# A change to a kernel

A Trainium2 kernel in Tile. Each change is traced through the code before it is run; then its result is given, and at the end why.

## The inputs

From the reference program:

~~~python
kernel_name = 'mk_decoder_postln_d1_seqx_r4_8301c0'
~~~

The reference program's inputs, by name, type and shape:

~~~text
x: float32 [2, 1024, 256]
ctx_1024: float32 [2, 77, 256]
mask_SxS2_bf1: bool [1024, 77]
L0_attn_w_qkv: float32 [256, 768]
L0_attn_w_proj: float32 [256, 256]
L0_xattn_Wq: float32 [256, 256]
L0_xattn_bq: float32 [256]
L0_xattn_Wk: float32 [256, 256]
L0_xattn_bk: float32 [256]
L0_xattn_Wv: float32 [256, 256]
L0_xattn_bv: float32 [256]
L0_xattn_Wo: float32 [256, 256]
L0_xattn_bo: float32 [256]
L0_ffn_w1_w: float32 [1024, 256]
L0_ffn_w1_s: float32 [1024]
L0_ffn_w2_w: float32 [1024, 256]
L0_ffn_w2_s: float32 [1024]
L0_ffn_h1_w: float32 [1024, 1024]
L0_ffn_h1_s: float32 [1024]
L0_ffn_h2_w: float32 [1024, 1024]
L0_ffn_h2_s: float32 [1024]
L0_ffn_w3_w: float32 [256, 1024]
L0_ffn_w3_s: float32 [256]
~~~

## The kernel

This version passes the check below.

~~~python
from contextlib import ExitStack, contextmanager
from types import SimpleNamespace
import concourse.bass as bass
import concourse.tile as tile
from concourse import mybir
from concourse._compat import with_exitstack
from concourse.masks import make_causal_mask, make_identity
F32 = mybir.dt.float32
BF16 = mybir.dt.bfloat16
U8 = mybir.dt.uint8
U16 = mybir.dt.uint16
I32 = mybir.dt.int32
AF = mybir.ActivationFunctionType
ALU = mybir.AluOpType
AX = mybir.AxisListType
PSUM = bass.MemoryType.PSUM
P = 128
B, T, C, L = 2, 1024, 256, 77
H, D = 16, 16
NG = 4
DV = D + 1
NT = T // P
KC = C // P
FF = 1024
FC = FF // P
KT = 4
KB = KT * P
CHUNKS = ((0, 0, 2), (0, 2, 2), (1, 0, 4), (0, 4, 4), (1, 4, 4))
SLICE = 1024
N12, NH, N3 = FC // 2, FC, 2
NEG = -3.0e38
EPS = 1e-5
@with_exitstack
def kernel_body(ctx: ExitStack, tc: tile.TileContext, a: dict, out: bass.AP):
    nc = tc.nc
    def pool(name, bufs=1, side="left", **kw):
        return ctx.enter_context(tc.tile_pool(name=name, bufs=bufs, side=side, **kw))
    const = pool("const")
    xpool = pool("x")
    wself = pool("wself")
    wcross = pool("wcross")
    keys = pool("keys")
    queries = pool("queries")
    pl = SimpleNamespace()
    @contextmanager
    def part():
        with ExitStack() as mine:
            for name, bufs in (("small", 4), ("work", 2), ("probs", 2)):
                setattr(pl, name, mine.enter_context(tc.tile_pool(name=name, bufs=bufs)))
            for name, bufs in (("ps_u", 1), ("ps_o", 1), ("ps_f", 3)):
                setattr(pl, name, mine.enter_context(tc.tile_pool(name=name, bufs=bufs, space=PSUM)))
            yield mine
    def behind(ins, other, reason):
        tc.add_manual_dep(
            ins,
            other.name,
            mybir.DependencyInfo(mybir.DependencyClass.NoSync, mybir.DependencyReason.DATA),
            reason=reason,
        )
    class Engine:
        strict = False
        def __init__(self, engine):
            self.engine, self.last = engine, None
        def __getattr__(self, name):
            def emit(*args, **kw):
                ins = getattr(self.engine, name)(*args, **kw).ins
                if self.strict and self.last is not None:
                    behind(ins, self.last, "the order of the program")
                self.last = ins
                return ins
            return emit
    pe, dve, act = (Engine(e) for e in (nc.tensor, nc.vector, nc.scalar))
    matmul, filling = pe.matmul, pe.matmul
    @contextmanager
    def in_order():
        for e in (pe, dve, act):
            e.last = None
        Engine.strict = True
        yield
        Engine.strict = False
    def tiled(calls):
        first = None
        for args, kw in calls:
            if first is None or Engine.strict:
                first = matmul(*args, **kw)
                continue
            with tc.high_priority():
                behind(matmul(*args, **kw), first, "one set")
    def bank(name="pm"):
        return pl.ps_f.tile([P, 512], F32, tag="f", name=name)
    def scores_bank(name="su"):
        return [pl.ps_u.tile([P, 2, 512], F32, tag=f"u{i}", name=name) for i in range(2)]
    ident = const.tile([P, P], F32, name="ident")
    make_identity(nc, ident)
    ident_h = const.tile([P, P], BF16, name="ident_h")
    make_identity(nc, ident_h)
    causal = const.tile([P, P], BF16, name="causal")
    make_causal_mask(nc, causal, mask_val=NEG)
    minus_half = const.tile([P, 4], F32, name="minus_half")
    nc.gpsimd.memset(minus_half, -0.5)
    residual = [xpool.tile([P, C], F32, name=f"x_{i}", tag=f"x_{i}") for i in range(3 * KT)]
    xs = {}
    for n, (b, t0, nt) in enumerate(CHUNKS):
        for i in range(nt):
            xs[b, t0 + i] = residual[(0, 2, 4, 8, 0)[n] + i]
    def load_x(b, t):
        nc.sync.dma_start(xs[b, t], a["x"][b, t * P : (t + 1) * P, :])
    load_x(0, 0)
    wqkv = wself.tile([P, KC, 3 * C], F32, name="wqkv")
    nc.scalar.dma_start(wqkv, a["w_qkv"].rearrange("(k p) n -> p k n", p=P))
    rope = wself.tile([P, 2, NT, 2, D], F32, name="rope")
    nc.sync.dma_start(rope, a["rope"])
    for t in range(1, KT):
        load_x(0, t)
    wproj = wself.tile([P, KC, C], F32, name="wproj")
    nc.sync.dma_start(wproj, a["w_proj"].rearrange("(k p) n -> p k n", p=P))
    qk_pads = []
    for i in range(2):
        pad = wself.tile([P, 2, H, 32], F32, name=f"qk_pad{i}")
        nc.gpsimd.memset(pad, 0.0)
        nc.gpsimd.memset(pad[:, 1, :, D : D + 1], -1.0)
        qk_pads.append(pad)
    m_pad, mx_pad = (wself.tile([P, H, 32], F32, name=name) for name in ("m_pad", "mx_pad"))
    for pad in (m_pad, mx_pad):
        nc.gpsimd.memset(pad, 0.0)
    wq = wcross.tile([P, KC, NG, P], F32, name="wq")
    wo = wcross.tile([P, KC, C], F32, name="wo")
    bq = wcross.tile([P, NG], F32, name="bq")
    bk = wcross.tile([P, NG], F32, name="bk")
    bo = wcross.tile([1, C], F32, name="bo")
    ones = wcross.tile([1, P], F32, name="ones")
    nc.gpsimd.memset(ones, 1.0)
    maskq = wcross.tile([P, NT, L], BF16, name="maskq")
    maskk = wcross.tile([P, T], BF16, name="maskk")
    nc.gpsimd.memset(maskk, NEG)
    sc = wcross.tile([P, 4, FC], F32, name="sc")
    s3 = wcross.tile([P, C], F32, name="s3")
    kx = [wcross.tile([P, NG, P], F32, name=f"kx_{b}") for b in range(B)]
    vx = [wcross.tile([P, H * DV + 16], F32, name=f"vx_{b}") for b in range(B)]
    def values_of(v, h):
        return v[..., h * DV : h * DV + 32]
    def heads_of(v):
        return v[..., : H * DV].rearrange("p (h d) -> p h d", h=H)
    def cross_keys():
        with ExitStack() as first:
            wkv = first.enter_context(tc.tile_pool(name="wkv", bufs=1))
            ctx_sb = wkv.tile([L, B, C], F32, name="ctx_sb")
            nc.sync.dma_start(ctx_sb, a["ctx"].rearrange("b l c -> l b c"))
            wk = wkv.tile([P, KC, NG, P], F32, name="wk")
            nc.sync.dma_start(wk, a["wkT"].rearrange("(k p) (g n) -> p k g n", p=P, g=NG))
            wv = wkv.tile([P, KC, C], F32, name="wv")
            nc.sync.dma_start(wv, a["wvT"].rearrange("(k p) n -> p k n", p=P))
            bv = wkv.tile([1, C], F32, name="bv")
            for w, name in ((bk, "bk"), (bv, "bv"), (bq, "bq"), (bo, "bo")):
                nc.sync.dma_start(w, a[name])
            mask_u8 = wkv.tile([P, NT, L], U8, name="mask_u8")
            nc.sync.dma_start(mask_u8, a["mask"].rearrange("(t p) l -> p t l", p=P))
            maskT_u8 = wkv.tile([L, T], U8, name="maskT_u8")
            nc.sync.dma_start(maskT_u8, a["maskT"])
            nc.sync.dma_start(wq, a["wqT"].rearrange("(k p) (g n) -> p k g n", p=P, g=NG))
            nc.sync.dma_start(wo, a["woT"].rearrange("(k p) n -> p k n", p=P))
            dve.tensor_scalar(maskq, mask_u8, 1.0, -NEG, ALU.subtract, ALU.mult)
            dve.tensor_scalar(maskk[:L], maskT_u8, 1.0, -NEG, ALU.subtract, ALU.mult)
            dve.tensor_scalar(bq, bq, 0.25, None, ALU.mult)
            for b in range(B):
                ct = wkv.tile([P, KC, L], F32, name=f"ctxT_{b}")
                pt = bank("pt")
                for k in range(KC):
                    pe.transpose(pt[:, k * L : (k + 1) * L], ctx_sb[:, b, k * P : (k + 1) * P], ident[:L, :L])
                dve.tensor_copy(ct, pt[:, : KC * L].rearrange("p (k l) -> p k l", k=KC))
                yield 1
                nc.gpsimd.memset(kx[b], 0.0)
                pm = bank()
                for g in range(NG):
                    for k in range(KC):
                        matmul(
                            pm[:, g * P : g * P + L], wk[:, k, g, :], ct[:, k, :], start=(k == 0), stop=(k == KC - 1)
                        )
                for g in range(NG):
                    act.activation(kx[b][:, g, :L], pm[:, g * P : g * P + L], AF.Identity, bias=bk[:, g : g + 1])
                yield 1
                nc.gpsimd.memset(vx[b], 1.0)
                pm = bank()
                for k in range(KC):
                    matmul(pm[:L, :C], ct[:, k, :], wv[:, k, :], start=(k == 0), stop=False)
                matmul(pm[:L, :C], ones[:, :L], bv, start=False, stop=True)
                act.copy(heads_of(vx[b])[:L, :, :D], pm[:L, :C].rearrange("p (h d) -> p h d", h=H))
                yield 1
    def add_residual(xt, ps, mv):
        dve.tensor_tensor(xt, ps, xt, ALU.add)
        stats = pl.small.tile([P, 6], F32, tag="stats", name="stats")
        dve.bn_stats(stats, xt)
        dve.bn_aggr(mv, stats)
    def normalize(tiles, mv):
        rstd = pl.small.tile([P, len(tiles)], F32, tag="rstd", name="rstd")
        nc.gpsimd.tensor_scalar(rstd, mv[:, :, 1], EPS, None, ALU.add)
        nc.gpsimd.tensor_tensor(rstd, rstd, minus_half[:, : len(tiles)], ALU.pow)
        for i, xt in enumerate(tiles):
            dve.tensor_scalar(xt, xt, mv[:, i, 0:1], rstd[:, i : i + 1], ALU.subtract, ALU.mult)
    def transposed_tokens(b, t0, n, name="xTc"):
        xT = pl.work.tile([P, KC, n * P], F32, tag=name, name=name, bufs=1)
        for k in range(KC):
            pt = bank("pt")
            for i in range(n):
                pe.transpose(pt[:, i * P : (i + 1) * P], xs[b, t0 + i][:, k * P : (k + 1) * P], ident)
            dve.tensor_copy(xT[:, k, :], pt[:, : n * P])
            yield 0.12 * n
        return xT
    def skewed(n, *stages):
        for t in range(n + len(stages) - 1):
            for s, stage in enumerate(stages):
                if 0 <= t - s < n:
                    yield stage(t - s)
    def turned_maxima(pad):
        pt = bank("pt")
        for g in range(NG):
            pe.transpose(pt[:, g * P : (g + 1) * P], pad[:, 4 * g : 4 * g + 4, :].rearrange("p h d -> p (h d)"), ident)
        return pt
    def add_maxima(pt, q, cols):
        dve.tensor_tensor(q[:, :, cols], pt.rearrange("p (g n) -> p g n", g=NG), q[:, :, cols], ALU.add)
    def finish(b, t0, n, osb, w, bias):
        ys, yTs = {}, {}
        mv = pl.small.tile([P, n, 2], F32, tag="mv", name="mv")
        def divided(i):
            pt = bank("pt")
            for g in range(NG):
                pe.transpose(pt[:, g * P : (g + 1) * P], osb[:, g, i * P : (i + 1) * P], ident)
            pov = pt.rearrange("p (h d) -> p h d", h=H)
            rec = pl.small.tile([P, H, 1], F32, tag="rec", name="rec")
            dve.reciprocal(rec, pov[:, :, D : D + 1])
            ys[i] = pl.work.tile([P, C], F32, tag="y", name="y")
            dve.tensor_tensor(
                ys[i].rearrange("p (h d) -> p h d", h=H), pov[:, :, :D], rec.to_broadcast([P, H, D]), ALU.mult
            )
            return 0.5
        def turned(i):
            pt = bank("pt")
            for k in range(KC):
                pe.transpose(pt[:, k * P : (k + 1) * P], ys[i][:, k * P : (k + 1) * P], ident)
            yTs[i] = pl.work.tile([P, KC, P], F32, tag="yT", name="yT")
            act.copy(yTs[i], pt[:, : KC * P].rearrange("p (k n) -> p k n", k=KC))
            return 0.4
        def projected(i):
            pm = bank()
            for k in range(KC):
                matmul(pm[:, :C], yTs[i][:, k, :], w[:, k, :], start=(k == 0), stop=(bias is None and k == KC - 1))
            if bias is not None:
                matmul(pm[:, :C], ones, bias, start=False, stop=True)
            add_residual(xs[b, t0 + i], pm[:, :C], mv[:, i, :])
            return 0.4
        yield from skewed(n, divided, turned, projected)
        normalize([xs[b, t0 + i] for i in range(n)], mv)
        yield 3
    kTs = [keys.tile([P, NG, KB], F32, name=f"kT{i}") for i in range(3)]
    vs = [keys.tile([P, KT, H * DV + 16], F32, name=f"v{i}") for i in range(3)]
    for t in vs:
        nc.gpsimd.memset(t, 1.0)
    kT, v = ({(0, 0): t[0], (1, 0): t[1], (0, 1): t[2], (1, 1): t[2]} for t in (kTs, vs))
    qs = [queries.tile([P, NG, KB], F32, name=f"q{i}") for i in range(2)]
    turn = [0]
    def sooner_first():
        x = turn[0]
        return 2 * x, 2 * x + 1, 2 - 2 * x, 3 - 2 * x
    def exponentials(su, cols):
        n = cols.stop - cols.start
        halves = [pl.probs.tile([P, 2, n], F32, tag=f"pr{i}", name=f"pr{i}") for i in range(2)]
        turn[0] = 1 - turn[0]
        x, y = turn[0], 1 - turn[0]
        dve.tensor_copy(halves[y], su[y][:, :, cols])
        act.activation(halves[x], su[x][:, :, cols], AF.Exp)
        act.activation(halves[y], halves[y], AF.Exp)
        return halves
    def largest(to, su, groups, r):
        first, other = (t[:, :, : groups * r].rearrange("p j (g r) -> p j g r", g=groups) for t in su)
        if starving[0]:
            aside = pl.probs.tile([P, 2, KB], F32, tag="pr1", name="aside")[:, :, : groups * r]
            aside = aside.rearrange("p j (g r) -> p j g r", g=groups)
            act.copy(aside, other)
            other = aside
        dve.tensor_reduce(to[:, :2], first, AX.X, ALU.max)
        dve.tensor_reduce(to[:, 2:], other, AX.X, ALU.max)
    starving = [True]
    phase = [""]
    def project(b, t0, n, q):
        kb = t0 // KT
        half = D // 2
        xTs = {}
        def turned_tokens(i):
            pt = bank("pt")
            for k in range(KC):
                pe.transpose(pt[:, k * P : (k + 1) * P], xs[b, t0 + i][:, k * P : (k + 1) * P], ident)
            xTs[i] = pl.work.tile([P, KC, P], F32, tag="xT", name="xT")
            act.copy(xTs[i], pt[:, : KC * P].rearrange("p (k n) -> p k n", k=KC))
            return 0.3
        def queries_and_keys(i):
            t, pad = t0 + i, qk_pads[i % 2]
            pq = bank("pq")
            for k in range(KC):
                matmul(pq, xTs[i][:, k, :], wqkv[:, k, : 2 * C], start=(k == 0), stop=(k == KC - 1))
            qk4 = pq.rearrange("p (s h d) -> p s h d", s=2, h=H)
            turned = pl.work.tile([P, 2, H, D], F32, tag="turned", name="turned", bufs=1)
            for lo, hi in ((0, half), (half, 0)):
                dve.tensor_tensor(
                    turned[:, :, :, lo : lo + half],
                    qk4[:, :, :, hi : hi + half],
                    rope[:, 1, t, :, lo : lo + half].unsqueeze(2).to_broadcast([P, 2, H, half]),
                    ALU.mult,
                )
            dve.tensor_tensor(
                pad[:, :, :, :D], qk4, rope[:, 0, t].unsqueeze(2).to_broadcast([P, 2, H, D]), ALU.mult
            )
            add = nc.gpsimd if b or t0 else dve
            add.tensor_tensor(pad[:, :, :, :D], pad[:, :, :, :D], turned, ALU.add)
            return 0.3
        def its_values(i):
            pv = bank("pv")
            for k in range(KC):
                matmul(pv[:, :C], xTs[i][:, k, :], wqkv[:, k, 2 * C :], start=(k == 0), stop=(k == KC - 1))
            act.copy(heads_of(v[b, kb][:, (t0 + i) % KT])[:, :, :D], pv[:, :C].rearrange("p (h d) -> p h d", h=H))
            return 0.3
        def padded(s):
            def of_tile(i):
                pt = bank("pt")
                for g in range(NG):
                    pe.transpose(
                        pt[:, g * P : (g + 1) * P],
                        qk_pads[i % 2][:, s, 4 * g : 4 * g + 4, :].rearrange("p h d -> p (h d)"),
                        ident,
                    )
                pt = pt.rearrange("p (g n) -> p g n", g=NG)
                if s:
                    at = (t0 + i) % KT
                    act.copy(kT[b, kb][:, :, at * P : (at + 1) * P], pt)
                else:
                    dve.tensor_copy(q[:, :, i * P : (i + 1) * P], pt)
                return 0.3
            return of_tile
        def both(*stages):
            return lambda i: sum(stage(i) for stage in stages)
        yield from skewed(n, turned_tokens, both(queries_and_keys, its_values), both(padded(0), padded(1)))
    def spans_of(t):
        kb, i = divmod(t, KT)
        spans = [(kk, 0, KB) for kk in range(kb)]
        if i:
            spans.append((kb, 0, i * P))
        return spans + [(kb, i * P, (i + 1) * P)]
    def maxima(b, t0, n, q):
        late = None
        for i in range(n):
            cols = slice(i * P, (i + 1) * P)
            spans = spans_of(t0 + i)
            part = pl.small.tile([P, len(spans), NG, 4], F32, tag="part", name="part")
            for m, (kk, c0, c1) in enumerate(spans):
                diagonal = m == len(spans) - 1
                r = c1 - c0
                gs = 512 // r
                for g0 in range(0, NG, gs):
                    gm = min(gs, NG - g0)
                    su = scores_bank()
                    calls = []
                    if diagonal:
                        for j in range(4):
                            to = su[j // 2][:, j % 2, :].rearrange("p (g n) -> p g n", g=NG)
                            mask = causal.unsqueeze(1).to_broadcast([P, NG, P])
                            calls.append(((to, ident_h, mask), dict(start=True, stop=False)))
                    for gi in range(gm):
                        for j in range(4):
                            rows = slice(32 * j, 32 * j + 32)
                            calls.append(
                                (
                                    (
                                        su[j // 2][:, j % 2, gi * r : (gi + 1) * r],
                                        q[rows, g0 + gi, cols],
                                        kT[b, kk][rows, g0 + gi, c0:c1],
                                    ),
                                    dict(start=not diagonal, stop=(not diagonal or gi == gm - 1)),
                                )
                            )
                    tiled(calls)
                    turned = turned_maxima(m_pad) if late else None
                    largest(part[:, m, g0 : g0 + gm, :].rearrange("p g j -> p j g"), su, gm, r)
                    if late:
                        add_maxima(turned, q, late)
                        late = None
                    phase[0] = "maxima"
                    yield (1.6 if starving[0] else 2.6) * gm * r / KB
            dve.tensor_reduce(m_pad[:, :, D], part.rearrange("p n g j -> p (g j) n"), AX.X, ALU.max)
            late = cols
            phase[0] = "maxima"
            yield 0.3 if i < n - 1 else 1.6
        add_maxima(turned_maxima(m_pad), q, late)
        yield 1.2
    def weights_and_values(n, steps, q, fill):
        late, po = None, [None]
        def weigh(g, first, last, pr, heads, q0):
            if first:
                po[0] = pl.ps_o.tile([P, n * P], F32, tag="o", name="po")
            tiled(
                ((po[0][32 * j : 32 * j + 32, q0:], heads(j), pr[j // 2][:, j % 2]), dict(start=first, stop=last))
                for j in range(4)
            )
            if last:
                dve.tensor_copy(q[:, g, :], po[0])
        for m, (g, first, last, scores, weights, heads, q0) in enumerate(steps):
            su = scores_bank()
            tiled(scores(su))
            pr = weights(su)
            if late:
                weigh(*late)
            late = (g, first, last, pr, heads, q0)
            phase[0] = "values"
            yield m % 2 * 2 * fill
        weigh(*late)
        phase[0] = ""
        yield 0.8
    def values(b, t0, n, q):
        nk = t0 + n
        def step(g, k):
            q0 = max(0, k - t0) * P
            at = k % KT
            def scores(su):
                for j in sooner_first():
                    rows = slice(32 * j, 32 * j + 32)
                    key = kT[b, k // KT][rows, g, at * P : (at + 1) * P]
                    yield (su[j // 2][:, j % 2, q0 : n * P], key, q[rows, g, q0:]), dict(start=True, stop=True)
            def weights(su):
                pr = exponentials(su, slice(q0, n * P))
                if k >= t0:
                    for half in (pr[turn[0]], pr[1 - turn[0]]):
                        nc.gpsimd.affine_select(
                            out=half[:, :, :P],
                            in_=half[:, :, :P],
                            compare_op=ALU.is_ge,
                            fill=0.0,
                            base=0,
                            pattern=[[0, 2], [1, P]],
                            channel_multiplier=-1,
                        )
                return pr
            def heads(j):
                return values_of(v[b, k // KT][:, at], 4 * g + j)
            return g, k == 0, k == nk - 1, scores, weights, heads, q0
        yield from weights_and_values(n, [step(g, k) for g in range(NG) for k in range(nk)], q, 0.43)
    def cross(b, t0, n, qx):
        x1T = yield from transposed_tokens(b, t0, n)
        for g in range(NG):
            pm = bank()
            for k in range(KC):
                matmul(pm[:, : n * P], wq[:, k, g, :], x1T[:, k, :], start=(k == 0), stop=(k == KC - 1))
            act.activation(qx[:, g, :], pm[:, : n * P], AF.Identity, bias=bq[:, g : g + 1], scale=0.25)
            yield 0.2
        late = None
        for i in range(n):
            cols = slice(i * P, (i + 1) * P)
            su = scores_bank()
            calls = []
            for j in range(4):
                to = su[j // 2][:, j % 2, : NG * L].rearrange("p (g l) -> p g l", g=NG)
                mask = maskq[:, t0 + i, :].unsqueeze(1).to_broadcast([P, NG, L])
                calls.append(((to, ident_h, mask), dict(start=True, stop=False)))
            for g in range(NG):
                for j in range(4):
                    rows = slice(32 * j, 32 * j + 32)
                    calls.append(
                        (
                            (su[j // 2][:, j % 2, g * L : (g + 1) * L], qx[rows, g, cols], kx[b][rows, g, :L]),
                            dict(start=False, stop=(g == NG - 1)),
                        )
                    )
            tiled(calls)
            turned = turned_maxima(mx_pad) if late else None
            top = pl.small.tile([P, NG, 4], F32, tag="top", name="top")
            largest(top.rearrange("p g j -> p j g"), su, NG, L)
            if late:
                add_maxima(turned, qx, late)
            dve.tensor_scalar(mx_pad[:, :, D], top.rearrange("p g j -> p (g j)"), NEG / 3, None, ALU.max)
            late = cols
            phase[0] = "maxima"
            yield 1.6
        add_maxima(turned_maxima(mx_pad), qx, late)
        yield 0.8
        def step(g):
            def scores(su):
                mask = maskk[:, t0 * P : (t0 + n) * P]
                for j in sooner_first():
                    yield (su[j // 2][:, j % 2, : n * P], ident_h, mask), dict(start=True, stop=False)
                for j in sooner_first():
                    rows = slice(32 * j, 32 * j + 32)
                    yield (su[j // 2][:, j % 2, : n * P], kx[b][rows, g, :], qx[rows, g, :]), dict(start=False, stop=True)
            def weights(su):
                return exponentials(su, slice(0, n * P))
            return g, True, True, scores, weights, lambda j: values_of(vx[b], 4 * g + j), 0
        yield from weights_and_values(n, [step(g) for g in range(NG)], qx, 0.4)
        yield from finish(b, t0, n, qx, wo, bo)
    def slices_of(w, dtype):
        for i in range(N12 + 2 * NH + N3):
            t = pl.wffn.tile([P, SLICE], dtype, tag="wf", name="wf")
            nc.sync.dma_start(t, w[i])
            yield t
    def gated(pg, pu, hid, f):
        gate = pl.acts.tile(list(pg.shape), F32, tag="gate", name="gate", bufs=2)
        act.activation(gate, pg, AF.Silu, scale=sc[:, 0, f : f + 1])
        dve.scalar_tensor_tensor(hid[:, f, :], pu, sc[:, 1, f : f + 1], gate, ALU.mult, ALU.mult)
    deferred = []
    def later(steps, do):
        if not attending[0]:
            do()
            return
        deferred.append([steps, do])
    def stepped():
        for entry in deferred:
            entry[0] -= 1
        extra = 0.0
        while deferred and deferred[0][0] <= 0:
            extra += deferred.pop(0)[1]() or 0.0
        return extra
    attending = [False]
    def evicted(pf, nxt, s, f):
        if phase[0] == "maxima":
            act.activation(nxt[:, f, :], pf, AF.Identity, scale=sc[:, s, f : f + 1])
        else:
            dve.tensor_scalar(nxt[:, f, :], pf, sc[:, s, f : f + 1], None, ALU.mult)
    def hidden(pf, nxt, s, f, alone):
        if alone:
            act.activation(nxt[:, f, :], pf, AF.Gelu, scale=sc[:, s, f : f + 1])
            return
        dve.tensor_scalar(nxt[:, f, :], pf, sc[:, s, f : f + 1], None, ALU.mult)
        if f % 4 == 3:
            act.activation(nxt[:, f - 3 : f + 1, :], nxt[:, f - 3 : f + 1, :], AF.Gelu)
    def summed(pf, xt, mv):
        o = pl.acts.tile([P, C], F32, tag="o", name="o")
        dve.tensor_tensor(o, pf[:, :C], s3, ALU.mult)
        add_residual(xt, o, mv)
    def written(b, t0, n, mv):
        normalize([xs[b, t0 + i] for i in range(n)], mv)
        for i in range(n):
            nc.sync.dma_start(out[b, (t0 + i) * P : (t0 + i + 1) * P, :], xs[b, t0 + i])
        written_out.add((b, t0))
    def feed_forward(b, t0, n, alone):
        slices = slices_of(a["wf"], F32)
        x2T = yield from transposed_tokens(b, t0, n)
        hid = pl.acts.tile([P, FC, n * P], F32, tag="hid", name="hid")
        for f in range(FC):
            if f % 2 == 0:
                w = next(slices).rearrange("p (f s k n) -> p f s k n", f=2, s=2, k=KC)
            pg, pu = (bank(name)[:, : n * P] for name in ("pg", "pu"))
            for s, ps in ((0, pg), (1, pu)):
                for k in range(KC):
                    filling(ps, w[:, f % 2, s, k, :], x2T[:, k, :], start=(k == 0), stop=(k == KC - 1))
                if s:
                    gated(pg, pu, hid, f)
                yield 0.43 * n
        for s in (2, 3):
            nxt = pl.acts.tile([P, FC, n * P], F32, tag="hid" if s == 3 else "mid", name="nxt")
            for f in range(FC):
                w = next(slices).rearrange("p (k n) -> p k n", k=FC)
                pf = bank("pf")[:, : n * P]
                for k in range(FC):
                    filling(pf, w[:, k, :], hid[:, k, :], start=(k == 0), stop=(k == FC - 1))
                    if k % 2:
                        yield 0.43 * n
                hidden(pf, nxt, s, f, alone)
            hid = nxt
        w3 = [next(slices).rearrange("p (k n) -> p k n", n=C) for _ in range(N3)]
        per = FC // N3
        mv = pl.small.tile([P, n, 2], F32, tag="mv", name="mv")
        for i in range(n):
            pf = bank("pf")
            for k in range(FC):
                filling(
                    pf[:, :C],
                    hid[:, k, i * P : (i + 1) * P],
                    w3[k // per][:, k % per, :],
                    start=(k == 0),
                    stop=(k == FC - 1),
                )
            summed(pf, xs[b, t0 + i], mv[:, i, :])
            yield 3.44
        written(b, t0, n, mv)
    def word_halves(x):
        both = x.bitcast(BF16).rearrange("p k (n two) -> p k n two", two=2)
        return both[..., 1], both[..., 0]
    def planes_of(x, mid):
        upper, lower = word_halves(x)
        return upper, mid, lower
    def split(x, mid, k, spare=False):
        upper, lower = word_halves(x)
        left = pl.acts.tile([P, 1, x.shape[-1]], F32, tag="left", name="left", bufs=2)
        sub = nc.gpsimd if spare else dve
        sub.tensor_tensor(left[:, 0, :], x[:, k, :], upper[:, k, :], ALU.subtract)
        left_upper = word_halves(left)[0][:, 0, :]
        if phase[0] == "values":
            nc.gpsimd.tensor_copy(mid[:, k, :], left_upper)
            dve.tensor_tensor(lower[:, k, :], left[:, 0, :], left_upper, ALU.subtract)
        else:
            act.copy(mid[:, k, :], left_upper)
            nc.gpsimd.tensor_tensor(lower[:, k, :], left[:, 0, :], left_upper, ALU.subtract)
    def planes_summed(sums, K, step, early):
        runs = [[(p, k) for k in range(early) for p in range(3)]] if early else []
        if len(sums) > 1:
            runs += [[(p, k) for k in range(early, K)] for p in range(3)]
        else:
            runs += [[(p, k) for k in range(early, K) for p in range(3)]]
        for r, products in enumerate(runs):
            while deferred and early and r == 1:
                yield None
            for ps, operands in sums:
                for m, (p, k) in enumerate(products):
                    filling(
                        ps,
                        *operands(p, k),
                        start=(r == 0 and m == 0),
                        stop=(r == len(runs) - 1 and m == len(products) - 1),
                    )
                    if m % 2:
                        yield 2 * step
    prepared, through, behind_gate = {}, set(), []
    def prepare(b, t0, n):
        x2T = yield from transposed_tokens(b, t0, n, "x2T")
        xmid = pl.acts.tile([P, KC, n * P], BF16, tag="xmid", name="xmid")
        for k in range(KC):
            split(x2T, xmid, k)
        prepared[b, t0] = planes_of(x2T, xmid)
        yield 1.5
    def feed_forward_exact(b, t0, n, alone):
        slices = slices_of(wh, BF16)
        N = n * P
        step = 0.215 * n / KT
        if (b, t0) not in prepared:
            yield from prepare(b, t0, n)
        planes = prepared[b, t0]
        def layer(name):
            x = pl.acts.tile([P, FC, N], F32, tag=name, name=name)
            mid = pl.acts.tile([P, FC, N], BF16, tag=name + "m", name=name + "m")
            return x, mid
        def batch(x, mid, f0):
            def activated():
                act.activation(x[:, f0 : f0 + 4, :], x[:, f0 : f0 + 4, :], AF.Gelu)
                return 2.7 if phase[0] == "values" else 0.0
            def in_parts(f):
                def do():
                    split(x, mid, f)
                    split(x, mid, f + 1)
                return do
            if phase[0] == "maxima":
                activated()
                wait = 1
            else:
                later(1, activated)
                wait = 2
            later(wait, in_parts(f0))
            later(wait + (phase[0] == "maxima"), in_parts(f0 + 2))
        def weighted_by(w, planes):
            return lambda p, k: (w[:, k, :], planes[p][:, k, :])
        hid, mid = layer("hid")
        for f in range(FC):
            if f % 2 == 0:
                w = next(slices).rearrange("p (f s k n) -> p f s k n", f=2, s=2, k=KC)
            pg, pu = (bank(name)[:, :N] for name in ("pg", "pu"))
            sums = [(ps, weighted_by(w[:, f % 2, s], planes)) for s, ps in ((0, pg), (1, pu))]
            for group in [sums] if f == 0 else [[x] for x in sums]:
                yield from planes_summed(group, KC, step, 0)
            gated(pg, pu, hid, f)
            if f:
                split(hid, mid, f - 1, phase[0] == "maxima")
            if f == 1 and behind_gate:
                behind_gate.pop()()
        split(hid, mid, FC - 1)
        through.add((b, t0))
        early = 6
        for s in (2, 3):
            planes = planes_of(hid, mid)
            nxt, nmid = layer("hid" if s == 3 else "mid")
            for f0 in (0, 2, 3, 4, 5, 6, 7):
                fs = (0, 1) if f0 == 0 else (f0,)
                sums = []
                for f in fs:
                    w = next(slices).rearrange("p (k n) -> p k n", k=FC)
                    sums.append((bank("pf")[:, :N], weighted_by(w, planes)))
                yield from planes_summed(sums, FC, step, early if f0 == 0 else 0)
                for f, (pf, _) in zip(fs, sums):
                    if alone:
                        hidden(pf, nxt, s, f, alone)
                        split(nxt, nmid, f)
                        continue
                    evicted(pf, nxt, s, f)
                    if f % 4 == 3:
                        batch(nxt, nmid, f - 3)
            early = 6 if alone else 4
            hid, mid = nxt, nmid
        planes = planes_of(hid, mid)
        w3 = [next(slices).rearrange("p (k n) -> p k n", n=C) for _ in range(N3)]
        per = FC // N3
        mv = pl.small.tile([P, n, 2], F32, tag="mv", name="mv")
        def of_tokens(i):
            cols = slice(i * P, (i + 1) * P)
            return lambda p, k: (planes[p][:, k, cols], w3[k // per][:, k % per, :])
        for i0 in (0, *range(2, n)):
            tiles = (0, 1) if i0 == 0 else (i0,)
            sums = [(bank("pf")[:, :C], of_tokens(i)) for i in tiles]
            yield from planes_summed(sums, FC, 0.107, early if i0 == 0 else 0)
            for i, (pf, _) in zip(tiles, sums):
                summed(pf, xs[b, t0 + i], mv[:, i, :])
        if alone:
            written(b, t0, n, mv)
        else:
            behind_gate.append(lambda: written(b, t0, n, mv))
    def survey(flag):
        with ExitStack() as first:
            raw = first.enter_context(tc.tile_pool(name="raw", bufs=3))
            seen = raw.tile([P, N12 + 2 * NH + N3], F32, name="seen", bufs=1)
            for i in range(N12 + 2 * NH + N3):
                w = raw.tile([P, SLICE], F32, tag="w", name="w")
                nc.sync.dma_start(w, a["wf"][i])
                low = w.bitcast(U16).rearrange("p (n two) -> p n two", two=2)[..., 0]
                nc.vector.tensor_reduce(seen[:, i : i + 1], low, AX.X, ALU.max)
                h = raw.tile([P, SLICE], BF16, tag="h", name="h")
                nc.scalar.copy(h, w.bitcast(BF16).rearrange("p (n two) -> p n two", two=2)[..., 1])
                nc.sync.dma_start(wh[i], h)
                yield 1
            most = raw.tile([P, 1], F32, name="most", bufs=1)
            nc.vector.tensor_reduce(most, seen, AX.X, ALU.max)
            pm = bank()
            matmul(pm[:1, :1], most, all_ones, start=True, stop=True)
            nc.vector.tensor_scalar(flag, pm[:1, :1], 0.0, None, ALU.is_gt)
            yield 1
    def chain(*parts):
        for g in parts:
            yield from g
    def together(*streams):
        live = [[g, pace, 0.0] for g, pace in streams]
        while live:
            s = min(live, key=lambda s: s[2] / s[1])
            try:
                step = next(s[0])
                s[2] += step
                yield step
            except StopIteration:
                live.remove(s)
    def beside(work, filler):
        attending[0] = True
        credit = 0.0
        for step in work:
            credit += step + stepped()
            while credit > 0:
                took = next(filler, None)
                starving[0] = took is None
                credit -= took or credit
            yield step
        attending[0] = starving[0] = False
        while deferred:
            stepped()
        yield from filler
    def run(g):
        for _ in g:
            pass
    attended, written_out, exactly = set(), set(), [False]
    def queries_of(n):
        return qs[n % 2][:, :, : CHUNKS[n][2] * P]
    def start(n):
        yield from project(*CHUNKS[n], queries_of(n))
    def top(n):
        yield from maxima(*CHUNKS[n], queries_of(n))
    def load(n):
        b, t0, nt = CHUNKS[n]
        for t in range(t0, t0 + nt):
            load_x(b, t)
    def weighted(n):
        if n == 3:
            assert {(0, 0), (0, 2)} <= written_out
            load(4)
        yield from values(*CHUNKS[n], queries_of(n))
    def rest(n):
        yield from finish(*CHUNKS[n], queries_of(n), wproj, None)
        yield from cross(*CHUNKS[n], queries_of(n))
        if exactly[0] and CHUNKS[n - 1][:2] in through:
            yield from prepare(*CHUNKS[n])
        attended.add(n)
    def fed(n, forward):
        while n not in attended:
            yield None
        yield from forward(*CHUNKS[n], n == len(CHUNKS) - 1)
    def attention():
        for n in (2, 3):
            load(n)
        for i, name in enumerate(("w1_s", "w2_s", "h1_s", "h2_s")):
            nc.sync.dma_start(sc[:, i, :], a[name])
        nc.sync.dma_start(s3, a["w3_s"].partition_broadcast(P))
        yield from together((rest(0), 1.0), (start(1), 0.2))
    wh = ctx.enter_context(tc.tile_pool(name="wh", bufs=1, space=bass.MemoryType.DRAM)).tile(
        [N12 + 2 * NH + N3, P, SLICE], BF16, name="wh"
    )
    flag = wcross.tile([1, 1], I32, name="flag")
    all_ones = const.tile([P, 1], F32, name="all_ones")
    nc.gpsimd.memset(all_ones, 1.0)
    with part():
        run(start(0))
        run(together((chain(top(0), weighted(0), cross_keys(), attention()), 1.0), (survey(flag), 0.8)))
    other_weights = nc.values_load(flag, min_val=0, max_val=1)
    def beside_each_other(forward, wbufs):
        starving[0] = True
        attended.clear()
        attended.add(0)
        written_out.clear()
        exactly[0] = forward is feed_forward_exact
        with part() as mine, in_order():
            pl.wffn = mine.enter_context(tc.tile_pool(name="wffn", bufs=wbufs))
            pl.acts = mine.enter_context(tc.tile_pool(name="acts", bufs=1))
            last = len(CHUNKS) - 1
            parts = [top(1)]
            for n in range(1, last):
                parts += [weighted(n), together((rest(n), 1.0), (chain(start(n + 1), top(n + 1)), 0.6))]
            parts += [weighted(last), rest(last)]
            run(beside(chain(*parts), chain(*(fed(n, forward) for n in range(last + 1)))))
    with tc.If(other_weights == 0) as exact:
        beside_each_other(feed_forward_exact, 4)
    with exact.Else():
        beside_each_other(feed_forward, 4)
def _rope_tables():
    import numpy as np
    half = D // 2
    theta = (1.0 / np.float32(10000.0) ** (np.arange(half, dtype=np.float32) / np.float32(half))).astype(np.float32)
    freqs = np.arange(T, dtype=np.float32)[:, None] * theta[None, :]
    cos = np.repeat(np.cos(freqs), 2, axis=-1)
    sin = np.repeat(np.sin(freqs), 2, axis=-1)
    sin[:, :half] *= -1.0
    both = np.stack([cos, sin]).astype(np.float32).reshape(2, NT, P, D).transpose(2, 0, 1, 3)
    scale = np.float32(D ** (-0.5))
    return np.stack([both * scale, both], axis=3)
def _padded_heads(w, after=0.0):
    import numpy as np
    w = w.reshape(*w.shape[:-1], H, D)
    padded = np.zeros((*w.shape[:-1], 32), w.dtype)
    padded[..., :D] = w
    padded[..., D] = after
    return padded.reshape(*w.shape[:-2], H * 32)
def _slices(i):
    import numpy as np
    def tiles(w):
        w = w.reshape(w.shape[0] // P, P, w.shape[1] // P, P)
        return w.transpose(0, 3, 2, 1)
    w12 = np.stack([tiles(i["L0_ffn_w1_w"]), tiles(i["L0_ffn_w2_w"])], axis=2)
    w12 = w12.reshape(N12, 2, P, 2 * KC * P).transpose(0, 2, 1, 3).reshape(N12, P, SLICE)
    h = [tiles(i[f"L0_ffn_{n}_w"]).reshape(NH, P, SLICE) for n in ("h1", "h2")]
    w3 = i["L0_ffn_w3_w"].T.reshape(N3, FC // N3, P, C).transpose(0, 2, 1, 3).reshape(N3, P, SLICE)
    return np.concatenate([w12, *h, w3])
def kernel(**inputs):
    import numpy as np
    import concourse.bacc as bacc
    from concourse.bass_utils import run_bass_kernel_spmd
    i = {k: np.asarray(v) for k, v in inputs.items()}
    given = {
        "x": i["x"],
        "ctx": i["ctx_1024"],
        "mask": i["mask_SxS2_bf1"].view(np.uint8),
        "maskT": i["mask_SxS2_bf1"].view(np.uint8).T,
        "rope": _rope_tables(),
        "w_qkv": i["L0_attn_w_qkv"],
        "w_proj": i["L0_attn_w_proj"],
        "wqT": _padded_heads(i["L0_xattn_Wq"].T),
        "wkT": _padded_heads(i["L0_xattn_Wk"].T),
        "wvT": i["L0_xattn_Wv"].T,
        "woT": i["L0_xattn_Wo"].T,
        "bq": _padded_heads(i["L0_xattn_bq"]).reshape(NG, P).T,
        "bk": _padded_heads(i["L0_xattn_bk"], -1.0).reshape(NG, P).T,
        "bv": i["L0_xattn_bv"].reshape(1, C),
        "bo": i["L0_xattn_bo"].reshape(1, C),
        "wf": _slices(i),
        "w1_s": i["L0_ffn_w1_s"].reshape(FC, P).T,
        "w2_s": i["L0_ffn_w2_s"].reshape(FC, P).T,
        "h1_s": i["L0_ffn_h1_s"].reshape(FC, P).T,
        "h2_s": i["L0_ffn_h2_s"].reshape(FC, P).T,
        "w3_s": i["L0_ffn_w3_s"],
    }
    nc = bacc.Bacc("TRN2", target_bir_lowering=False, num_devices=1)
    arrays, aps = {}, {}
    for name, v in given.items():
        v = np.ascontiguousarray(v)
        arrays[f"in_{name}_dram"] = v
        aps[name] = nc.dram_tensor(
            f"in_{name}_dram", v.shape, mybir.dt.from_np(v.dtype), kind="ExternalInput"
        ).ap()
    out = nc.dram_tensor("out_0_dram", (B, T, C), F32, kind="ExternalOutput").ap()
    with tile.TileContext(nc) as tc:
        kernel_body(tc, aps, out)
    r = run_bass_kernel_spmd(nc, [arrays], core_ids=[0])
    return r.results[0]["out_0_dram"]
~~~

## The check

Each version is built for the chip and then run in the instruction-level simulator with its race detector on. The run must end, and the outputs must be finite and agree with the reference within bounds. A version can fail by a data race, a semaphore race, a deadlock, NaN or inf, wrong values, a read of memory that it has not written, or a refusal by the build. The simulator fills memory that was never written with NaN and refuses most reads of bytes that still belong to an earlier tile. Tile gives a tile its slot at its first write; tiles of one tag take their slots in the order in which the code first writes them, while other ready work may be reordered; a deadlock over slots is found when the kernel is built. The race detector takes semaphore waits and drains, with what follows from them, as order. Queue order serves between TensorE's matmuls and transposes, except in the row-tile case below; on another engine it does not order a compute instruction's write after an earlier compute instruction's read, whatever the distance. It also counts as data races, when nothing orders them, two engines on one PSUM bank and 32-partition quadrant, reads included; two matmuls from different row tiles of one tiling mode into one bank and quadrant; and two Pool instructions in which different Q7 cores both read or both write the same 16 partitions, the cores being counted from each operand's start partition. A wait on an engine's compute instruction covers its earlier compute instructions. Most reads of SBUF or PSUM bytes last written under another tensor's name are refused, padding included.

## Change 1, to the kernel above

~~~diff
--- before.py
+++ after.py
@@ -272,7 +272,7 @@
         return halves
     def largest(to, su, groups, r):
         first, other = (t[:, :, : groups * r].rearrange("p j (g r) -> p j g r", g=groups) for t in su)
-        if starving[0]:
+        if not Engine.strict:
             aside = pl.probs.tile([P, 2, KB], F32, tag="pr1", name="aside")[:, :, : groups * r]
             aside = aside.rearrange("p j (g r) -> p j g r", g=groups)
             act.copy(aside, other)
@@ -440,7 +440,7 @@
             def heads(j):
                 return values_of(v[b, k // KT][:, at], 4 * g + j)
             return g, k == 0, k == nk - 1, scores, weights, heads, q0
-        yield from weights_and_values(n, [step(g, k) for g in range(NG) for k in range(nk)], q, 0.43)
+        yield from weights_and_values(n, [step(g, k) for g in range(NG) for k in range(nk)], q, 0.43 * (nk > KT))
     def cross(b, t0, n, qx):
         x1T = yield from transposed_tokens(b, t0, n)
         for g in range(NG):
~~~

### Trace

1. The diff, hunk by hunk.
 - Hunk 1, `largest`: the condition for copying `su[1]` into `aside` (tag "pr1") changes from `starving[0]` to `not Engine.strict`.
 - Hunk 2, `values`: the fill becomes `0.43 * (nk > KT)`. It is 0 for chunks 0, 1, 2 (nk = 2, 4, 4) and stays 0.43 for chunks 3 and 4 (nk = 8). No tile or shape changes; only the yields that pace `together` and `beside` do.

2. Hunk 1. Part one runs with strict False and `starving` True, so `aside` is used as before. In the strict part VectorE reduces `su[1]` directly, with one PSUM input, which the Trainium skill's PSUM page allows. Fewer "pr1" tiles are made and the yields still read `starving[0]`. No fault here.

3. Hunk 2, part one. Could the pools raw and wkv close out of order? `top(0)` gives 7.9 and `weighted(0)` now 0.8, so wkv lives from about 8.7 to 14.7, while survey holds raw until 23/0.8 = 28.75. The nesting holds.

4. Hunk 2, strict part, Else branch. `beside` runs the filler until its sum F reaches the work sum W. New W:
 - `top(1)`: 1.6+5.2+0.3+7.8+2.6+1.6+1.2 = 20.3.
 - `weighted(1)`: sixteen zeros and 0.8 (was 7.68), so 21.1.
 - `rest(1)` 18.88 plus `start(2)`+`top(2)` 35.7: 75.68.
 - `weighted(2)` 0.8: 76.48.
 - `rest(2)` 27.76 plus `start(3)`+`top(3)` 77.3: 181.54.
 - `weighted(3)` 14.56: 196.10.
 - `rest(3)` plus `start(4)`+`top(4)` 105.06: 301.16.
 - `weighted(4)` 14.56: 315.72.

5. F in `feed_forward`. For n=2: 0.48 + 16·0.86 + 64·0.86 + 2·3.44 = 76.16. For n=4: 0.96 + 27.52 + 110.08 + 13.76 = 152.32. Chunks 0 to 3 start at 0, 76.16, 152.32 and 304.64. Each is attended before that (chunk 1 near 51, 2 near 121, 3 near 241), so no None intervenes.

6. Does `assert {(0, 0), (0, 2)} <= written_out` hold? Else: chunk 1 is written once F passes 152.32, before W = 181.54. Exact: a two-tile chunk costs about 59, plus a few Nones from `deferred`, so chunk 2's `f == 1` comes near 141, against about 178 or more. It holds in both.

7. Who shares "xTc"? `x2T = yield from transposed_tokens(b, t0, n)` in `feed_forward` takes the default name, as does `x1T` in `cross`, with `bufs=1`. In the exact branch `prepare` passes "x2T", so only Else is exposed. Does `cross` write its tile while gate matmuls still to be emitted need the filler's?

8. Chunk 1's gate spans F 76.64 to 90.40. `cross` of chunk 2 starts after finish's 8.2 and 5.4 of the other stream, at W = 90.08. F has passed 89.54 and must run to 90.40, so the last gate read is already emitted. This escapes narrowly. Chunk 2's gate ends at 180.80, before `cross` of chunk 3 near 209.7.

9. Chunk 3's gate spans 305.60 to 333.12. `rest(4)` starts at 315.72 with no partner stream; after finish's 8.2, `cross` begins at W = 323.92. F stands at 305.60 + 11·1.72 = 324.52: f=5's gate product is emitted, while its up product and f=6, 7 are not. The former fill added 13.76, putting `cross` at 337.68, after the gate.

10. Following it on: `dve.tensor_copy(xT[:, k, :], ...)` first writes chunk 4's tile and needs the only slot, held until chunk 3's f=7 `filling(ps, w[...], x2T[...])`. After the two 0.48 yields W = 324.88, so the filler emits only f=5's second half (F = 326.24). Then `matmul(pm[...], wq[...], x1T[...])` is emitted ahead of f=6 and f=7.

11. `behind(ins, self.last, ...)` under `in_order` fixes that TensorE order, so the scheduler cannot pull f=7 forward. The x1T matmul waits on the copy, the copy on the slot, the slot on f=7, and f=7 on the x1T matmul: a closed cycle.

12. Weighing. `largest`, the pool nesting and the assertion close. The "xTc" cycle in the Else branch is certain on every schedule, and both branches are built, so it is met even if the inputs take the exact branch. The forecast is a deadlock over slots found when the kernel is built.

Verdict before the run: it deadlocks (chance of passing: 5 in 100).

### Result

The version deadlocked.

~~~text
DeadlockException: Deadlock detected!
Tile xTc_14984 (needed by I-14990, InstTensorCopy from kernel.py::66) is waiting for a slot of tag 'xTc' (without tag= or offset=, a tile's tag is its name) of pool 'work' (bufs=1); all of that tag's slots are held by xTc_14460.
Tile wf_15383 (needed by I-15384, InstDMACopy from kernel.py::498) is waiting for a slot of tag 'wf' (without tag= or offset=, a tile's tag is its name) of pool 'wffn' (bufs=4); all of that tag's slots are held by wf_15044, wf_15203, wf_15344, wf_15371.
If the tiles on a line above must be live at the same time, raise bufs= for their tag or give some of them another tag.
  line 884, in kernel: with tile.TileContext(nc) as tc:
~~~

## Trying a fix

Steps 9 to 11 found it: `xTc_14984`, needed by copy `I-14990`, is chunk 4's `x1T`; `xTc_14460`, holding the one slot, is chunk 3's `x2T`. `wf_15383` waits downstream, since matmuls behind the stalled one hold its four slots. The cure to try is the filler's tile on its own tag, whatever the pacing.

~~~diff
--- before.py
+++ after.py
@@ -539,5 +539,5 @@
     def feed_forward(b, t0, n, alone):
         slices = slices_of(a["wf"], F32)
-        x2T = yield from transposed_tokens(b, t0, n)
+        x2T = yield from transposed_tokens(b, t0, n, "x2T")
         hid = pl.acts.tile([P, FC, n * P], F32, tag="hid", name="hid")
         for f in range(FC):
~~~

With tag "x2T", `cross` waits only on earlier `cross` tiles, and successive `x2T` tiles are made by the filler in order, so the cycle opens. The tag adds 4 KiB per partition to "work" in the Else branch; the exact branch already has it, beside larger "acts" tiles, so space should suffice. Both edits of the change stay. What remains is an unseen hazard from the shifted pacing, chiefly deferred splits in the exact branch. Chance of passing: 88 in 100.

The patched version passed the check.

The run confirms the forecast: with its own tag the filler's tile no longer blocks `cross`, 4 KiB more per partition fits in "work", and no deferred split fails the check (the patched version was not run on a chip). The patch cures the fault, adds no order and keeps both hunks. It gives up that space in the Else branch. Raising `bufs=1` in `transposed_tokens` for the Else branch alone is another place to mend, which was not run.

## Why change 1 failed

Two streams emitted under forced engine orders may share a slot only if the last read of the tile that holds it does not wait, through those orders, data or other slots, on the first write of its successor. Emitting that read before that write is enough to keep it from waiting through the forced orders. Here `in_order` sets the orders, and the yields place the two streams within them. With the old fill, the 13.76 now removed put `cross` of chunk 4 at 337.68, after the gate's end at 333.12, so spacing alone protected these lines.

On a chip. The build stops while the instructions are being ordered, so no program exists and nothing reaches a chip.

The trace in hindsight. The forecast of the trace was right, and steps 9 to 11 decided it. A recount gives the same work total 315.72, filler starts 76.16, 152.32 and 304.64, and near miss 90.08 against 90.40. Step 6's exact-branch values, "near 141" and "about 178", were estimates; the failing build had reached the end of `tile.TileContext`, past the Python `assert` in both branches, and the patched version passed, which settles that doubt. The trace did not foresee the message's `wf` line, likely a consequence of the first wait: it went away with the one tag.

To carry over. When a change alters the yields that interleave two streams under a forced engine order, list every tag whose slots both streams take, and recount whether the last use of the tile that holds a slot is still emitted before the first write of the tile that needs it. If it is not, follow the engine orders, the data and the other slots to see whether that last use waits on that write.
